# A change to a kernel

A Trainium2 kernel in raw Bass. Each change is traced through the code before it is run; then its result is given, and at the end why.

## The inputs

The reference program's inputs, by name, type and shape:

~~~text
x: float32 [16, 256, 256]
ctx_1024: float32 [16, 77, 256]
L0_xattn_Wq: float32 [256, 256]
L0_xattn_bq: float32 [256]
L0_xattn_Wkv: float32 [256, 512]
L0_xattn_bkv: float32 [512]
L0_xattn_Wp: float32 [256, 256]
L0_xattn_bp: float32 [256]
L0_ffn_ln_g: float32 [256]
L0_ffn_ln_b: float32 [256]
L0_ffn_router_w: float32 [256, 8]
L0_ffn_eg: float32 [8, 256]
L0_ffn_eb: float32 [8, 256]
L0_ffn_W1: float32 [8, 256, 1024]
L0_ffn_b1: float32 [8, 1024]
L0_ffn_W2: float32 [8, 256, 1024]
L0_ffn_b2: float32 [8, 1024]
L0_ffn_Wo: float32 [8, 1024, 256]
L0_ffn_bo: float32 [8, 256]
~~~

## The kernel

This version passes the check below. Parts that the changes do not touch are left out, as marked.

~~~python
from contextlib import ExitStack
import numpy as np
import concourse.bass as bass
from concourse import mybir
from concourse.alu_op_type import AluOpType as ALU
F32 = mybir.dt.float32
F32R = mybir.dt.float32r
BF16 = mybir.dt.bfloat16
I32 = mybir.dt.int32
U32 = mybir.dt.uint32
ACTF = mybir.ActivationFunctionType
AXX = mybir.AxisListType.X
P = 128
BATCH, SEQ, D = 16, 256, 256
CTX = 77
HEADS, HD = 16, 16
# ... lines 17 to 20 left out
TOKENS = BATCH * SEQ
NT = TOKENS // P
PAIRS = NT // 2
DC = D // P
HC = HIDDEN // P
HPC = HEADS // DC
HPB = HPC // 2
HALF = HPB * HD
# ... lines 29 to 96 left out
    after = j + 2 if kinds[0:2] == "HQ" else j + 1
# ... lines 98 to 151 left out
PR, ZR = 4, 5
MV = 4
SCALE = 1.0 / float(np.sqrt(HD))
FIRST_ROUND, OVERLAP = -5, NT
LAST_ROUND = NT + 8
LATE_GATES = PAIRS - 3
SCORES_OF_BATCH = 8
KEY_PIECES = 3 * HPC
def misc_turns():
    order = []
    for i in range(FIRST_ROUND, LAST_ROUND + 1):
        even, nb = i % 2 == 0, i // 2 + 1
        batch = 0 <= nb < BATCH
        uses = [("attn", i - 2)] if 0 <= i - 2 < NT else []
        uses += [("k", nb // 2)] if batch and even and nb % 2 == 0 else []
        uses += [("v", nb)] if batch and even else []
        uses += [("q", nb)] if batch and not even else []
        uses += [("logits", i - 5)] if 0 <= i - 5 < NT else []
        uses += [("proj", i - 2)] if 0 <= i - 2 < NT else []
        uses += [("place", i // 2 - 4)] if even and 0 <= i // 2 - 4 < PAIRS else []
        uses += [("xn", i + 3)] if 0 <= i + 3 < NT else []
        uses += [("xf", i - 4)] if 0 <= i - 4 < NT else []
        uses += [("rows", 0), ("rows", 1)] if i == NT - 2 else []
        order += [(i, u) for u in uses]
    turns, last, side = {}, [None, None], 0
    for i, u in order:
        side = 1 if i >= OVERLAP + LAG else 1 - side
        turns[u] = (side, last[side])
        last[side] = u
    return turns, last
def build(nc, a, out):
    with ExitStack() as ctx:
        scope = [ctx]
        def sb(name, shape, dt=F32):
            return scope[-1].enter_context(nc.sbuf_tensor(name, shape, dt))
        def sem(name):
            return ctx.enter_context(nc.semaphore(name))
        def sems(name, n):
            return [sem(f"{name}{i}") for i in range(n)]
        z_rows = nc.dram_tensor("z_rows", [EXPERTS * CAP, ZW], F32, kind="Internal").ap()
        v_flat = nc.dram_tensor("v_flat", [BATCH, KEYS, VW], F32, kind="Internal").ap()
        f_const, f_bv, f_rows, f_wk, f_wv, f_wq, f_wp, f_router = (
            sem(n) for n in ("f_const", "f_bv", "f_rows", "f_wk", "f_wv", "f_wq", "f_wp",
                             "f_router"))
        f_x, f_ctx = sems("f_x", XR), sems("f_ctx", 2)
        f_kblocks, f_vstore, f_vload = (sems(n, 2) for n in ("f_kblocks", "f_vstore", "f_vload"))
        f_x1, f_put = sems("f_x1_", 3), sems("f_put", ZR)
        f_dump, f_pad, f_scatter = sem("f_dump"), sem("f_pad"), sem("f_scatter")
        f_raw, f_whole = sems("f_raw", 3), sems("f_whole", 2)
        f_par, f_zg = sems("f_par", PR), sems("f_zg", 2)
        (bq_ready, setup_ready, half_ready, zeros_ready, ones_ready, mv_ready, blocks_ready) = (
            sem(n) for n in ("bq_ready", "setup_ready", "half_ready", "zeros_ready",
                             "ones_ready", "mv_ready", "blocks_ready"))
        (x_summed, x_var, xn_made, xb_made, x1_made, x1_summed, x1_var, y_made,
         xf_part, xf_made, xf_summed, xf_var, z_made, rstd_step, rstd_made) = (
# ... lines 207 to 215 stand in the diff
            sem(n) for n in ("k_out", "k_high", "xn_t_out", "q_out", "q_high",
                             "exp_made", "probs_t_out", "attn_t_out", "xf_t_out", "logits_out"))
        (k_mm, v_mm, xn_t_mm, q_mm, scores_mm, probs_t_mm, values_mm, attn_t_mm, proj_mm,
         xf_t_mm, logits_mm, place_mm) = (
            sem(n) for n in ("k_mm", "v_mm", "xn_t_mm", "q_mm", "scores_mm",
                             "probs_t_mm", "values_mm", "attn_t_mm", "proj_mm", "xf_t_mm",
                             "logits_mm", "place_mm"))
        (picked, chosen_made, both_made, cum_made, gap_made, gap_exp, gate_sum_made, g1_made,
         g2_made, marked, place_read, slot_made, totals_out, table_step, early_known, pads_known,
         full_known, half_known, quarter_known) = (
            sem(n) for n in ("picked", "chosen_made", "both_made", "cum_made", "gap_made",
                             "gap_exp", "gate_sum_made", "g1_made", "g2_made", "marked",
                             "place_read", "slot_made", "totals_out", "table_step",
                             "early_known", "pads_known", "full_known", "half_known",
                             "quarter_known"))
        (w_high, w_low, rows_t_mm, rows_scaled, rows_high, rows_low, gate_mm, up_mm, down_mm,
         gate_out, gate_clipped, silu_made, hid_made, hid_clipped, hid_high, hid_low, y_added,
         y_clipped, y_scaled, last_mm, last_added, last_clipped, first_found, part_gates, gate_known, token_kept) = (
            sem(n) for n in ("w_high", "w_low", "rows_t_mm", "rows_scaled", "rows_high",
                             "rows_low", "gate_mm", "up_mm", "down_mm", "gate_out",
                             "gate_clipped", "silu_made", "hid_made", "hid_clipped", "hid_high",
                             "hid_low", "y_added", "y_clipped", "y_scaled", "last_mm", "last_added", "last_clipped",
                             "first_found",
                             "part_gates", "gate_known", "token_kept"))
        banks = [ctx.enter_context(nc.psum_tensor(f"bank{i}", [P, 512], F32)) for i in range(8)]
        const = sb("const", [P, C_END])
        ident = const[:, C_IDENT:C_IDENT + P]
        iota = const[:, C_IOTA:C_IOTA + P]
        half = sb("half", [P, 3])
        no_sums = sb("no_sums", [1, EXPERTS])
        silu_loaded = sb("silu_loaded", [P, 1])
        count1 = sb("count1", [1, EXPERTS])
        count2 = sb("count2", [1, EXPERTS])
        over = sb("over", [1, EXPERTS, 16])
        (n_full1, end1, start1, taken1, halves, rest, pairs, end2, start2, taken2, left, end3,
         start3, row0, quarters, odd, end4, start4, taken4, last_row) = (
             sb(n, [1, EXPERTS]) for n in (
             "n_full1", "end1", "start1", "taken1", "halves", "rest", "pairs", "end2", "start2",
             "taken2", "left", "end3", "start3", "row0", "quarters", "odd", "end4", "start4",
             "taken4", "last_row"))
        begun = sb("begun", [1, MAX_HALF, EXPERTS])
        ended = sb("ended", [1, MAX_HALF, EXPERTS])
        row_in = sb("row_in", [1, MAX_HALF, EXPERTS])
        expert_f = sb("expert_f", [1, MAX_HALF])
        tables = {}
        for name, n in (("early", N_EARLY), ("full", N_LATE), ("half", MAX_HALF),
                        ("quarter", N_QUARTER)):
            tables[name] = (sb(f"{name}_expert", [1, n], I32), sb(f"{name}_row", [1, n], I32))
        tile_count = sb("tile_count", [1, 1], I32)
        pad_at = sb("pad_at", [1, EXPERTS], I32)
        par = [sb(f"par{i}", [P, X_END]) for i in range(PR)]
        bo_row = [sb(f"bo_row{i}", [P, D]) for i in range(PR)]
        is_first = sb("is_first", [P, 2, 4])
        gate = [sb(f"gate{i}", [P, 4]) for i in range(4)]
        token = [sb(f"token{i}", [P, 4], I32) for i in range(4)]
# ... lines 271 to 287 left out
        xn_t = [sb(f"xn_t{i}", [P, DC, SEQ]) for i in range(2)]
        q_t = sb("q_t", [P, DC, SEQ])
# ... lines 290 to 292 left out
        k_lo = [part[0][:, 2, :, :].rearrange("p c n -> p (c n)")[
            :, 0:DC * 2 * HPB * CTX].rearrange("p (m g h k) -> p m g h k", m=DC, g=2, h=HPB)
                for part in (wh, wl)]
        q_parts = [sb(f"q_parts{i}", [P, DC, 2, SEQ], F32R) for i in range(2)]
# ... lines 297 to 315 left out
        z = [sb(f"z{i}", [P, 2, ZW]) for i in range(ZR)]
# ... lines 317 to 332 left out
        both = sb("both", [P, NT, EXPERTS], BF16)
# ... lines 334 to 352 left out
        misc_read = {"attn": lambda i: (attn_t_out, i + 1),
                     "q": lambda b: (q_out, 2 * b + 2), "proj": lambda i: (x1_made, i + 1),
                     "xn": lambda i: (xn_t_out, i + 1), "logits": lambda i: (logits_out, i + 1),
                     "k": lambda b: (k_out, 2 * b + 2), "v": lambda b: (v_added, b + 1),
# ... lines 357 to 376 left out
        def puts(s, upto):
            return 64 * ((upto - s + ZR - 1) // ZR)
# ... lines 379 to 392 left out
        def sync_program(e):
# ... lines 394 to 403 left out
            def spread_keys(b):
                e.wait_ge(k_low, b // 2 + 1)
# ... lines 406 to 409 left out
                for h in range(HPC):
                    g, j = divmod(h, HPB)
                    part = slice(h * HD, (h + 1) * HD)
                    other = slice((1 - g) * HALF + j * HD, (1 - g) * HALF + (j + 1) * HD)
                    for rows_of, dst, w in ((part, k_hi, 0), (other, k_hi, 0), (part, k_lo, 1)):
                        e.dma_start(dst[b % 2][rows_of, :, g, j, :].bitcast(F32),
                                    k_parts[part, w, :, b % 2, :].bitcast(F32)).then_inc(
                                        f_kblocks[b % 2], 16)
            def store_values(b):
                e.wait_ge(v_added, b + 1)
                e.dma_start(v_flat[b].rearrange("(h k) d -> k h d", h=HEADS),
                            v_sb[b % 2][:, :, :]).then_inc(f_vstore[b % 2], 16)
            def load_values(b):
                e.wait_ge(f_vstore[b % 2], 16 * (b // 2 + 1))
                if b >= 2:
                    e.wait_ge(v_spread, 6 * (b - 1))
# ... lines 426 to 517 left out
            def wait_puts(upto):
                for s, fl in enumerate(f_put):
                    e.wait_ge(fl, puts(s, upto))
# ... lines 521 to 589 left out
                    e.wait_ge(fl, 16 * N_QUARTER)
                for s, fl in enumerate(f_par):
                    e.wait_ge(fl, 32 * ((tiles - s + PR - 1) // PR))
                for s, fl in enumerate(f_zg):
                    e.wait_ge(fl, 16 * ((tiles - s + 1) // 2))
                e.wait_ge(f_scatter, 16 * SUB0[tiles])
            for j in range(2, 4):
                tile(j)
            e.wait_ge(half_known, 1)
            count = e.value_load(tile_count[0:1, 0:1], min_val=MIN_TILES, max_val=MAX_TILES)
            tiles_from(e, 4, count, tile, ending)
        def pool_program(e):
            steps, kept = [0], [0]
            def stepped(instruction):
                steps[0] += 1
                instruction.then_inc(rstd_step, 1)
                e.wait_ge(rstd_step, steps[0])
            def make_xf(i):
                e.wait_ge(y_made, i + 1)
                if i == 0:
                    e.wait_ge(f_rows, 32)
                if i >= XFR:
                    e.wait_ge(xf_t_mm, i - XFR + 1)
                    e.wait_ge(z_made, i - XFR + 1)
                e.tensor_tensor(xf[i % XFR][:, :], y[i % 2][:, :], g_row, ALU.mult).then_inc(
                    xf_part, 1)
                e.wait_ge(xf_part, i + 1)
                e.tensor_tensor(xf[i % XFR][:, :], xf[i % XFR][:, :], b_row, ALU.add).then_inc(
                    xf_made, 1)
            def roots(r):
                q = r % MV
                if 0 <= r + 5 < NT:
                    e.wait_ge(x_var, r + 6)
                if 0 <= r - 2 < NT:
                    e.wait_ge(x1_var, r - 1)
                if 0 <= r - 4 < NT:
                    e.wait_ge(xf_var, r - 3)
                stepped(e.tensor_tensor(root[:, :], mv[:, q, :, 1], const[:, C_ADD:C_ADD + 3],
                                        ALU.add))
                stepped(e.tensor_tensor(root[:, :], root[:, :], half[:, :], ALU.pow))
                late = r - MV
                if 0 <= late + 5 < NT:
                    e.wait_ge(xn_made, late + 6)
                if 0 <= late - 2 < NT:
                    e.wait_ge(y_made, late - 1)
                if 0 <= late - 4 < NT:
                    e.wait_ge(z_made, late - 3)
                stepped(e.tensor_tensor(
                    scale[:, q, :, :], root[:, :].unsqueeze(1).broadcast_to([P, 2, 3]),
                    const[:, C_SIGN:C_SIGN + 6].rearrange("p (s k) -> p s k", s=2), ALU.mult))
                e.tensor_tensor(shift[:, q, :], mv[:, q, :, 0], scale[:, q, 1, :],
                                ALU.mult).then_inc(rstd_made, 1)
            def add_bp(i):
                if i == 0:
                    e.wait_ge(f_wp, 32)
# ... lines 645 to 650 stand in the diff
                    e.wait_ge(values_mm, 2 * b - 2)
                vm = const[:, C_VMASK:C_VMASK + KB * BLOCK_HEADS].rearrange(
                    "p (i j) -> p i j", i=KB)
                for j in range(BLOCK_HEADS):
                    for parts, lo, hi in ((P, 0, KB - 1), (TAIL, KB - 1, KB)):
                        e.tensor_tensor(
                            v_blocks[b % 2][0:parts, lo:hi, j, :], v_rep[b % 2][0:parts, lo:hi, :],
                            vm[0:parts, lo:hi, j:j + 1].broadcast_to([parts, hi - lo, VW]),
                            ALU.mult).then_inc(v_spread, 1)
            def put_rows(p):
                e.wait_ge(slot_made, p + 1)
                e.wait_ge(g2_made, min(p, LATE_GATES) + 1)
                e.wait_ge(marked, 2 * p + 2)
                e.wait_ge(z_made, 2 * p + 2)
                for t in range(2):
                    for k in range(2):
                        e.indirect_dma_start(
                            out=z_rows, out_offset=bass.IndirectOffsetOnAxis(
                                ap=slot[:, 2 * p + t, k:k + 1], axis=0),
                            in_=z[p % ZR][:, t, :], in_offset=None,
                            bounds_check=EXPERTS * CAP - 1, oob_is_err=True).then_inc(
                                f_put[p % ZR], 16)
            for i in range(2):
                for blocks in (k_hi, k_lo):
                    e.memset(blocks[i][:, :, :, :, :].bitcast(F32), 0.0).then_inc(blocks_ready, 1)
            e.memset(half[:, :], -0.5).then_inc(half_ready, 1)
            e.memset(zeros[:, :], 0.0).then_inc(zeros_ready, 1)
            for i in range(2):
                e.memset(v_sb[i][:, :, HD:VW], 1.0).then_inc(ones_ready, 1)
            e.memset(mv[:, :, :, :], 1.0).then_inc(mv_ready, 1)
            e.wait_ge(half_ready, 1)
            e.wait_ge(mv_ready, 1)
            e.wait_ge(f_const, 32)
            def keep(j):
                n, info = SUBS[j], zg[j % 2]
                e.wait_ge(f_zg[j % 2], 16 * (j // 2 + 1))
                e.wait_ge(f_par[j % PR], 32 * (j // PR + 1))
                if j >= 4:
                    e.wait_ge(f_scatter, 16 * SUB0[j - 3])
                    e.wait_ge(y_scaled, SUB0[j - 3])
                e.tensor_copy(token[j % 4][:, 0:n], info[:, 0:n, Z_TOKEN].bitcast(I32)).then_inc(
                    token_kept, 1)
                if j:
                    e.wait_ge(gate_known, j)
                e.tensor_scalar(is_first[:, 0, 0:n], info[:, 0:n, Z_FIRST],
                                par[j % PR][:, X_E:X_E + 1], None, ALU.is_equal).then_inc(
                                    first_found, 1)
                e.tensor_scalar(is_first[:, 1, 0:n], info[:, 0:n, Z_FIRST],
                                par[j % PR][:, X_E:X_E + 1], 1.0, ALU.is_equal,
                                ALU.subtract).then_inc(first_found, 1)
                e.wait_ge(first_found, 2 * j + 2)
                for k, col in enumerate((Z_G1, Z_G2)):
                    e.tensor_tensor(is_first[:, k, 0:n], is_first[:, k, 0:n], info[:, 0:n, col],
                                    ALU.mult).then_inc(part_gates, 1)
                e.wait_ge(part_gates, 2 * j + 2)
                e.tensor_tensor(gate[j % 4][:, 0:n], is_first[:, 0, 0:n], is_first[:, 1, 0:n],
                                ALU.subtract).then_inc(gate_known, 1)
            def scatter(j):
                if j == 0:
                    e.wait_ge(f_dump, 16 * (ROW_HALF // P))
                    for s, fl in enumerate(f_x1):
                        e.wait_ge(fl, 16 * ((NT - s + 2) // 3))
                e.wait_ge(token_kept, j + 1)
                for s in range(SUBS[j]):
                    e.wait_ge(y_scaled, SUB0[j] + s + 1)
                    if j and s == 0:
                        e.wait_ge(f_scatter, 16 * SUB0[j])
                    e.indirect_dma_start(
                        out=out, out_offset=bass.IndirectOffsetOnAxis(
                            ap=token[j % 4][:, s:s + 1], axis=0),
                        in_=yo[j % 2][:, s, :], in_offset=None, bounds_check=ROWS - 1,
                        oob_is_err=True, compute_op=ALU.add).then_inc(f_scatter, 16)
            for i in range(FIRST_ROUND, LAST_ROUND + 1):
                if 0 <= i - 3 < NT:
                    make_xf(i - 3)
                if i % 2 and 0 <= i // 2 + 1 < BATCH:
                    spread_values(i // 2 + 1)
                if i <= NT + 3:
# ... lines 729 to 734 stand in the diff
                if i == NT + 4:
                    put_rows(LATE_GATES - 2)
                    put_rows(LATE_GATES - 1)
                    keep(0)
            for p in range(LATE_GATES, PAIRS):
                put_rows(p)
            def tile(j, more=True):
                if more:
                    keep(j + 1)
                if j:
                    scatter(j - 1)
            def ending(tiles):
                scatter(tiles - 1)
            for j in range(2):
                tile(j)
            e.wait_ge(half_known, 1)
            count = e.value_load(tile_count[0:1, 0:1], min_val=MIN_TILES, max_val=MAX_TILES)
            tiles_from(e, 2, count, tile, ending)
        def act_program(e):
            def keys(t):
                ps = misc_of("k", t)
                e.wait_ge(k_mm, t + 1)
                if t:
                    e.wait_ge(k_low, t)
                    for fl in f_kblocks:
                        e.wait_ge(fl, 16 * KEY_PIECES * t)
                else:
                    e.wait_ge(f_const, 32)
                for m in range(DC):
                    e.activation(k_t[:, m, :, :].rearrange("p s k -> p (s k)"),
                                 ps[:, 2 * m * CTX:2 * (m + 1) * CTX], ACTF.Identity,
                                 bias=qk_bias[:, DC + m:DC + m + 1]).then_inc(k_out, 1)
                e.wait_ge(k_out, 2 * t + 2)
                e.activation(k_parts[:, 0, :, :, :], k_t[:, :, :, :], ACTF.Copy).then_inc(k_high, 1)
            def xn_t_copy(i):
                b, s = divmod(i, 2)
                e.wait_ge(xn_t_mm, i + 1)
                if b >= 2:
                    e.wait_ge(q_mm, b - 1)
                e.activation(xn_t[b % 2][:, :, s * P:(s + 1) * P],
                             misc_of("xn", i)[:, 0:DC * P].rearrange("p (c k) -> p c k", c=DC),
                             ACTF.Copy).then_inc(xn_t_out, 1)
            def queries(b):
                ps = misc_of("q", b)
# ... lines 779 to 784 stand in the diff
                    e.activation(q_t[:, m, :], ps[:, m * SEQ:(m + 1) * SEQ], ACTF.Identity,
                                 bias=bq_scaled[:, m:m + 1], scale=SCALE).then_inc(q_out, 1)
                e.wait_ge(q_out, 2 * b + 2)
                if b >= 2:
                    e.wait_ge(scores_mm, SCORES_OF_BATCH * (b - 1))
                for g in range(2):
                    part = slice(g * HALF, (g + 1) * HALF)
                    e.activation(q_parts[b % 2][part, :, g, :], q_t[part, :, :],
                                 ACTF.Copy).then_inc(q_high, 1)
            def exp_scores(i, m):
                e.wait_ge(less_max, 4 * i + 2 * m + 2)
                part = probs[i % 2][:, m * HPC:(m + 1) * HPC, :]
                e.activation(part, part, ACTF.Exp).then_inc(exp_made, 1)
            def probs_t_copy(i, g):
                ps = trans_bank[(3 * i + g) % 2]
                e.wait_ge(probs_t_mm, 3 * i + g + 1)
                if i >= 2 and g == 0:
                    e.wait_ge(values_mm, i - 1)
                k0 = 4 * g
                if g < 2:
                    e.activation(probs_t[i % 2][:, k0:k0 + 4, :],
                                 ps[:, :].rearrange("p (j k) -> p j k", k=P),
                                 ACTF.Copy).then_inc(probs_t_out, 1)
                else:
                    e.activation(probs_t[i % 2][:, k0, :], ps[:, 0:P], ACTF.Copy)
                    e.activation(probs_t[i % 2][0:TAIL, k0 + 1, :], ps[0:TAIL, P:2 * P],
                                 ACTF.Copy).then_inc(probs_t_out, 1)
            def attn_t_copy(i):
                e.wait_ge(attn_t_mm, i + 1)
                if i >= 2:
                    e.wait_ge(proj_mm, i - 1)
                e.activation(attn_t[i % 2][:, :, :],
                             misc_of("attn", i)[:, 0:DC * P].rearrange("p (c k) -> p c k", c=DC),
                             ACTF.Copy).then_inc(attn_t_out, 1)
            def xf_t_copy(i):
                e.wait_ge(xf_t_mm, i + 1)
                if i >= 2:
                    e.wait_ge(logits_mm, i - 1)
                e.activation(xf_t[i % 2][:, :, :],
                             misc_of("xf", i)[:, 0:DC * P].rearrange("p (c k) -> p c k", c=DC),
                             ACTF.Copy).then_inc(xf_t_out, 1)
            def logits_copy(i):
                e.wait_ge(logits_mm, i + 1)
                if i >= 2:
                    e.wait_ge(best_index, i - 1)
                e.activation(logits[i % 2][:, :], misc_of("logits", i)[:, 0:EXPERTS],
                             ACTF.Copy).then_inc(logits_out, 1)
            def make_xn(i):
                r, q = rstd_of(0, i)
                e.wait_ge(rstd_made, r + 6)
                if i >= 2:
                    e.wait_ge(xn_t_mm, i - 1)
                e.activation(xn[i % 2][:, :], xs[i % XR][:, :], ACTF.Identity,
                             bias=shift[:, q, 0:1], scale=scale[:, q, 0, 0:1]).then_inc(xn_made, 1)
            def make_y(i):
# ... lines 840 to 845 left out
            def make_z(i):
# ... lines 847 to 849 left out
                if p >= ZR and t == 0:
                    e.wait_ge(f_put[p % ZR], puts(p % ZR, p - ZR + 1))
                e.activation(z[p % ZR][:, t, 0:D], xf[i % XFR][:, :], ACTF.Identity,
                             bias=shift[:, q, 2:3], scale=scale[:, q, 0, 2:3]).then_inc(z_made, 1)
            def mark(p):
                e.wait_ge(picked, p + 1)
                if p >= ZR:
                    e.wait_ge(f_put[p % ZR], puts(p % ZR, p - ZR + 1))
                e.activation(z[p % ZR][:, :, Z_TOKEN].bitcast(I32),
                             const[:, C_TOKEN + 2 * p:C_TOKEN + 2 * p + 2], ACTF.Copy).then_inc(
                                 marked, 1)
                e.activation(z[p % ZR][:, :, Z_FIRST], pick[p % 2][:, :, 0], ACTF.Copy).then_inc(
                    marked, 1)
            def gate_exp(p0, p1):
                e.wait_ge(gap_made, p1)
                part = gates[:, 2 * p0:2 * p1]
                e.activation(part, part, ACTF.Exp).then_inc(gap_exp, 1)
# ... lines 867 to 982 left out
            def drain_rest(i):
# ... lines 984 to 989 left out
                if i % 2 == 0 and p < PAIRS:
                    if p < LATE_GATES:
                        gate_exp(p, p + 1)
                    if p == PAIRS - 1:
                        gate_exp(LATE_GATES, PAIRS)
                    if p in (LATE_GATES - 1, PAIRS - 1):
# ... lines 996 to 1048 left out
            for j in range(2):
                tile(j)
            e.wait_ge(half_known, 1)
            count = e.value_load(tile_count[0:1, 0:1], min_val=MIN_TILES, max_val=MAX_TILES)
            tiles_from(e, 2, count, tile, ending)
        def dve_program(e):
            steps = [0]
            def stepped(instruction):
                steps[0] += 1
                instruction.then_inc(table_step, 1)
                e.wait_ge(table_step, steps[0])
            def softmax_input(i, m):
                if m == 0 and i >= 2:
                    e.wait_ge(probs_t_mm, 3 * (i - 1))
                u0 = 4 * i + 2 * m
                for g in range(2):
                    u = u0 + g
                    hs = slice(m * HPC + g * HPB, m * HPC + (g + 1) * HPB)
                    view = score_bank[u % 3][:, 0:HPB * CTX].rearrange("p (h k) -> p h k", h=HPB)
                    e.wait_ge(scores_mm, u + 1)
                    e.tensor_reduce(maxes[i % 2][:, hs], view, AXX, ALU.max).then_inc(max_found, 1)
                for g in range(2):
                    u = u0 + g
                    hs = slice(m * HPC + g * HPB, m * HPC + (g + 1) * HPB)
                    view = score_bank[u % 3][:, 0:HPB * CTX].rearrange("p (h k) -> p h k", h=HPB)
                    e.wait_ge(max_found, u + 1)
                    e.tensor_tensor(probs[i % 2][:, hs, :], view,
                                    maxes[i % 2][:, hs].unsqueeze(2).broadcast_to([P, HPB, CTX]),
                                    ALU.subtract).then_inc(less_max, 1)
            def low_keys(t):
                e.wait_ge(k_high, t + 1)
                e.tensor_tensor(k_parts[:, 1, :, :, :], k_t[:, :, :, :],
                                k_parts[:, 0, :, :, :].bitcast(F32), ALU.subtract).then_inc(
                                    k_low, 1)
            def mv_free(r):
                if r - MV >= FIRST_ROUND:
                    e.wait_ge(rstd_made, r - MV + 6)
            def xf_sums(i):
                e.wait_ge(xf_made, i + 1)
                e.bn_stats(stats[:, 2, i % MV, :], xf[i % XFR][:, :]).then_inc(xf_summed, 1)
            def xf_variance(i):
                r, q = rstd_of(2, i)
                e.wait_ge(xf_summed, i + 1)
                mv_free(r)
                e.bn_aggr(mv[:, q, 2, :], stats[:, 2, i % MV, :]).then_inc(xf_var, 1)
            def make_x1(i):
                e.wait_ge(proj_mm, i + 1)
                e.wait_ge(xb_made, i + 1)
                if i >= 3:
                    e.wait_ge(f_x1[i % 3], 16 * (i // 3))
                    e.wait_ge(y_made, i - 2)
                e.tensor_tensor(x1[i % 3][:, :], misc_of("proj", i)[:, 0:D], xs[i % XR][:, :],
                                ALU.add).then_inc(x1_made, 1)
            def low_queries(b):
                for g in range(2):
# ... lines 1104 to 1111 stand in the diff
                e.bn_stats(stats[:, 1, i % MV, :], x1[i % 3][:, :]).then_inc(x1_summed, 1)
            def x1_variance(i):
                r, q = rstd_of(1, i)
                e.wait_ge(x1_summed, i + 1)
                mv_free(r)
                e.bn_aggr(mv[:, q, 1, :], stats[:, 1, i % MV, :]).then_inc(x1_var, 1)
            def x_sums(i):
                e.wait_ge(f_x[i % XR], 16 * (i // XR + 1))
                e.bn_stats(stats[:, 0, i % MV, :], xs[i % XR][:, :]).then_inc(x_summed, 1)
            def x_variance(i):
                r, q = rstd_of(0, i)
                e.wait_ge(x_summed, i + 1)
                mv_free(r)
                e.bn_aggr(mv[:, q, 0, :], stats[:, 0, i % MV, :]).then_inc(x_var, 1)
            def normalized(i):
                view = value_bank[:, 0:HEADS * VW].rearrange("p (h d) -> p h d", h=HEADS)
                e.wait_ge(values_mm, i + 1)
                e.reciprocal(recip[i % 2][:, :].unsqueeze(2), view[:, :, HD:VW]).then_inc(
                    recip_made, 1)
                e.wait_ge(recip_made, i + 1)
                if i >= 2:
                    e.wait_ge(attn_t_mm, i - 1)
                e.tensor_tensor(attn[i % 2][:, :].rearrange("p (h d) -> p h d", h=HEADS),
                                view[:, :, 0:HD],
                                recip[i % 2][:, :].unsqueeze(2).broadcast_to([P, HEADS, HD]),
                                ALU.mult).then_inc(attn_made, 1)
            def best_experts(i):
                p, t = divmod(i, 2)
                e.wait_ge(logits_out, i + 1)
                e.max(best[:, i, :], logits[i % 2][:, :]).then_inc(best_made, 1)
                e.wait_ge(best_made, i + 1)
                if t == 0 and p >= 2:
                    e.wait_ge(picked, p - 1)
                e.max_index(best_idx[p % 2][:, t, :], best[:, i, :], logits[i % 2][:, :]).then_inc(
                    best_index, 1)
            def add_value_bias(b):
                e.wait_ge(v_mm, b + 1)
                if b == 0:
                    e.wait_ge(f_bv, 16)
                    e.wait_ge(ones_ready, 2)
                if b >= 2:
                    e.wait_ge(f_vstore[b % 2], 16 * (b // 2))
                e.tensor_tensor(v_sb[b % 2][:, :, 0:HD],
                                misc_of("v", b)[0:CTX, 0:D].rearrange("k (h d) -> k h d", h=HEADS),
                                bv_row[0:CTX, :].rearrange("k (h d) -> k h d", h=HEADS),
                                ALU.add).then_inc(v_added, 1)
            def route(p):
                t0 = slice(2 * p, 2 * p + 2)
                if p >= 2:
                    e.wait_ge(marked, 2 * p - 2)
                e.wait_ge(best_index, 2 * p + 2)
                e.tensor_copy(pick[p % 2][:, :, :], best_idx[p % 2][:, :, 0:2]).then_inc(picked, 1)
                e.tensor_tensor(gates[:, t0], best[:, t0, 1], best[:, t0, 0],
                                ALU.subtract).then_inc(gap_made, 1)
                e.wait_ge(picked, p + 1)
# ... lines 1167 to 1198 left out
            def gate_norm(p0, p1):
                e.wait_ge(gap_exp, min(p0, LATE_GATES) + 1)
                for p in range(p0, p1):
                    if p >= ZR:
                        e.wait_ge(f_put[p % ZR], puts(p % ZR, p - ZR + 1))
                e.tensor_scalar(gate_sum[:, 2 * p0:2 * p1], gates[:, 2 * p0:2 * p1], 1.0, None,
                                ALU.add).then_inc(gate_sum_made, 1)
                e.wait_ge(gate_sum_made, min(p0, LATE_GATES) + 1)
                for p in range(p0, p1):
                    e.reciprocal(z[p % ZR][:, :, Z_G1], gate_sum[:, 2 * p:2 * p + 2]).then_inc(
                        g1_made, 1)
                for p in range(p0, p1):
                    e.wait_ge(g1_made, p + 1)
                    mul = e.tensor_tensor(z[p % ZR][:, :, Z_G2], gates[:, 2 * p:2 * p + 2],
                                          z[p % ZR][:, :, Z_G1], ALU.mult)
                mul.then_inc(g2_made, 1)
            def span(dst_n, dst_end, dst_start):
                stepped(e.tensor_tensor_scan(dst_end[:, :], dst_n[:, :], no_sums[:, :], 0.0, ALU.add,
                                             ALU.add))
                stepped(e.tensor_tensor(dst_start[:, :], dst_end[:, :], dst_n[:, :], ALU.subtract))
# ... lines 1219 to 1224 left out
            def spread_slots(n, end, start):
# ... lines 1226 to 1231 left out
                stepped(e.tensor_tensor(begun[:, 0:n, :], begun[:, 0:n, :], ended[:, 0:n, :],
                                        ALU.subtract))
# ... lines 1234 to 1264 left out
            def count_halves():
# ... lines 1266 to 1269 left out
                stepped(e.scalar_tensor_tensor(odd[:, :], halves[:, :], float(ROW_HALF),
                                               count2[:, :], ALU.mult, ALU.subtract))
                stepped(e.tensor_scalar(odd[:, :], odd[:, :], float(P), None, ALU.is_ge))
                stepped(e.scalar_tensor_tensor(quarters[:, :], halves[:, :], 2.0, odd[:, :],
                                               ALU.mult, ALU.subtract))
# ... lines 1275 to 1277 left out
                stepped(e.tensor_tensor(halves[:, :], halves[:, :], taken4[:, :], ALU.subtract))
# ... lines 1279 to 1282 left out
            def full_table():
                spread_slots(N_LATE, end2, start2)
                taken_by(taken2, N_LATE)
                stepped(e.tensor_tensor(row0[:, :], taken1[:, :], start2[:, :], ALU.subtract))
# ... lines 1287 to 1289 left out
            def half_table():
# ... lines 1291 to 1297 left out
                stepped(e.scalar_tensor_tensor(row0[:, :], taken2[:, :], 2.0, start3[:, :], ALU.mult,
                                               ALU.subtract))
# ... lines 1300 to 1322 left out
            def round_ops(i):
# ... lines 1324 to 1334 left out
                if not even and 0 <= p < PAIRS:
                    if p < LATE_GATES:
                        gate_norm(p, p + 1)
                    elif p == PAIRS - 1:
                        gate_norm(LATE_GATES, PAIRS)
# ... lines 1340 to 1376 left out
            def low_weights(j, w, c, more=True):
# ... lines 1378 to 1381 left out
                e.tensor_tensor(wl[q][:, w, c, :], raw[w][:, c, :], wh[q][:, w, c, :].bitcast(F32),
                                ALU.subtract).then_inc(w_low, 1)
            def low_rows(j):
# ... lines 1385 to 1388 left out
                e.tensor_tensor(xl[j % 2][:, :, 0:n], xa[:, :, 0:n],
                                xh[j % 2][:, :, 0:n].bitcast(F32), ALU.subtract).then_inc(
# ... lines 1391 to 1417 left out
            def low_hidden(n):
# ... lines 1419 to 1421 left out
                e.tensor_tensor(hl[n % (HR - 1)][:, :], hid[n % 3][:, :],
                                hh[n % HR][:, :].bitcast(F32), ALU.subtract).then_inc(hid_low, 1)
            def finish_tile(j):
                n = SUBS[j]
                e.wait_ge(down_mm, UNIT0[j + 1])
                if j == 1:
                    for s, fl in enumerate(f_put):
                        e.wait_ge(fl, puts(s, PAIRS))
# ... lines 1430 to 1453 left out
                at_low = rows_at(j)[3]
                for u in range(UNITS[j]):
                    n = UNIT0[j] + u
                    if more and u == at_low:
                        low_rows(j + 1)
                    if u:
                        for piece in splits(j, u - 1, more):
                            low_weights(*piece, more)
                    elif j:
                        for piece in splits(j - 1, UNITS[j - 1] - 1):
                            low_weights(*piece)
                    late(n, UNIT0[j + 1])
                    if not more and u == CLOSE_AT:
                        finish_tile(j - 1)
                        clip_out(j - 1)
                    clip_gate(n)
                    if more and u == LAG - 1 and j:
                        finish_tile(j - 1)
                    if outputs_after(j, u) is not None:
                        clip_out(outputs_after(j, u))
                    if j == 0:
                        round_ops(OVERLAP + u)
                        if u == UNITS[0] - 1:
                            count_halves()
                    if j == 1 and u == 0:
                        full_table()
                    if j == 1 and u == 2:
                        half_table()
                    if j == 2 and u == 2:
                        quarter_table()
            def ending(tiles):
                j = tiles - 1
                late(UNIT0[tiles], UNIT0[tiles])
                late(UNIT0[tiles] + 1, UNIT0[tiles])
                e.wait_ge(f_scatter, 16 * SUB0[j - 1])
                for s in range(SUBS[j]):
                    rows = yo[j % 2][:, s, :]
                    e.wait_ge(last_mm, s + 1)
                    e.tensor_tensor(rows, last_bank(j, s)[:, 0:D], bo_row[j % PR][:, :],
                                    ALU.add).then_inc(last_added, 1)
                    e.wait_ge(last_added, s + 1)
                    e.tensor_scalar(rows, rows, CLIP_OUT, -CLIP_OUT, ALU.min, ALU.max).then_inc(
                        last_clipped, 1)
            for j in range(2):
                tile(j)
            count = e.value_load(tile_count[0:1, 0:1], min_val=MIN_TILES, max_val=MAX_TILES)
            tiles_from(e, 2, count, tile, ending)
        def pe_program(e):
            def claim(name, i):
                bank, before = misc[name, i]
                if before:
                    e.wait_ge(*misc_read[before[0]](before[1]))
                return misc_bank[bank]
            def scores(i, m):
                b, s = divmod(i, 2)
# ... lines 1509 to 1514 stand in the diff
                        e.wait_ge(less_max, u0 + g - 2)
                    for k, ks in enumerate((k_hi, k_lo)):
                        mm = e.matmul(score_bank[(u0 + g) % 3][:, 0:HPB * CTX],
                                      q_parts[b % 2][:, m, g, s * P:(s + 1) * P],
                                      ks[b % 2][:, m, g, :, :].rearrange("p h k -> p (h k)"),
                                      start=(k == 0), stop=(k == 1))
                    mm.then_inc(scores_mm, 1)
            def transpose_probs(i, g):
                v = 3 * i + g
                ps = trans_bank[v % 2]
                flat = probs[i % 2][:, :, :].rearrange("p h k -> p (h k)")
                if g == 0:
                    e.wait_ge(exp_made, 2 * i + 2)
                if v >= 2:
                    e.wait_ge(probs_t_out, v - 1)
                for j, k in enumerate(range(4 * g, min(4 * g + 4, KB))):
                    size = P if k < KB - 1 else TAIL
                    mm = e.transpose(ps[0:size, j * P:(j + 1) * P], flat[:, k * P:k * P + size],
                                     ident)
                mm.then_inc(probs_t_mm, 1)
            def transpose_attn(i):
                ps = claim("attn", i)
                e.wait_ge(attn_made, i + 1)
                for c in range(DC):
                    mm = e.transpose(ps[:, c * P:(c + 1) * P], attn[i % 2][:, c * P:(c + 1) * P],
                                     ident)
                mm.then_inc(attn_t_mm, 1)
            def queries(b):
                ps = claim("q", b)
                e.wait_ge(xn_t_out, 2 * b + 2)
                if b == 0:
                    e.wait_ge(f_wq, 16)
                for m in range(DC):
                    for c in range(DC):
                        mm = e.matmul(ps[:, m * SEQ:(m + 1) * SEQ], wq[:, c, m * P:(m + 1) * P],
                                      xn_t[b % 2][:, c, :], start=(c == 0), stop=(c == DC - 1))
                mm.then_inc(q_mm, 1)
            def project(i):
                ps = claim("proj", i)
                e.wait_ge(attn_t_out, i + 1)
                if i == 0:
                    e.wait_ge(f_wp, 32)
                for c in range(DC):
                    mm = e.matmul(ps[:, 0:D], attn_t[i % 2][:, c, :], wp[:, c, :], start=(c == 0),
                                  stop=(c == DC - 1))
                mm.then_inc(proj_mm, 1)
            def transpose_xn(i):
                ps = claim("xn", i)
                e.wait_ge(xn_made, i + 1)
                for c in range(DC):
                    mm = e.transpose(ps[:, c * P:(c + 1) * P], xn[i % 2][:, c * P:(c + 1) * P],
                                     ident)
                mm.then_inc(xn_t_mm, 1)
            def twice(at, moving):
                size, n = moving.shape
# ... lines 1570 to 1574 left out
            def values(i):
                b = i // 2
                if i:
                    e.wait_ge(attn_made, i)
                if i % 2 == 0:
                    e.wait_ge(v_spread, 6 * (b + 1))
# ... lines 1581 to 1671 left out
            def round_second(i):
                if NT - 2 <= i < NT:
                    e.wait_ge(less_max, 4 * i)
# ... lines 1675 to 1692 left out
            def transpose_rows(j, cols):
                e.wait_ge(f_zg[j % 2], 16 * (j // 2 + 1))
                for c in cols:
                    if j == 0:
                        claim("rows", c)
                    elif j == 1:
                        e.wait_ge(less_max, 4 * NT)
# ... lines 1700 to 1710 left out
            def up(n, w, ps, free, done):
                j, u = UNIT_OF[n]
                cols = WIDTH if TYPES[j] == "F" else ROW_HALF
                if n == 0:
                    e.wait_ge(less_max, 4 * NT)
# ... lines 1716 to 1747 left out
            def down(n, more=True):
                j, u = UNIT_OF[n]
                q = split_before(j) % 2
                if u == 0:
                    if j:
                        e.wait_ge(y_added, YBANK0[j])
                    else:
                        e.wait_ge(attn_made, NT)
# ... lines 1756 to 1810 left out
            e.wait_ge(less_max, 4 * NT - 2)
# ... lines 1812 to 1852 left out
def kernel(**inputs):
# ... lines 1854 to 1898 left out
    return r.results[0]["out_rows"][0:TOKENS].reshape(BATCH, SEQ, D)
~~~

## The check

Each version is built for the chip and then run in the instruction-level simulator with its race detector on. The run must end, and the outputs must be finite and agree with the reference within bounds. A version can fail by a data race, a semaphore race, a deadlock, NaN or inf, wrong values, a read of memory that it has not written, or a refusal by the build. The simulator fills memory that was never written with NaN and refuses most reads of bytes that still belong to an earlier tile.

## Change 1, to the kernel above

~~~diff
--- before.py
+++ after.py
@@ -207,9 +207,9 @@
             sem(n) for n in ("x_summed", "x_var", "xn_made", "xb_made", "x1_made",
                              "x1_summed", "x1_var", "y_made", "xf_part", "xf_made",
                              "xf_summed", "xf_var", "z_made", "rstd_step", "rstd_made"))
-        (k_low, q_low, v_added, v_spread, max_found, less_max, recip_made, attn_made, best_made,
+        (k_low, q_low, q_late, v_added, v_spread, max_found, less_max, recip_made, attn_made, best_made,
          best_index) = (
-            sem(n) for n in ("k_low", "q_low", "v_added", "v_spread", "max_found", "less_max",
+            sem(n) for n in ("k_low", "q_low", "q_late", "v_added", "v_spread", "max_found", "less_max",
                              "recip_made", "attn_made", "best_made", "best_index"))
         (k_out, k_high, xn_t_out, q_out, q_high, exp_made, probs_t_out, attn_t_out,
          xf_t_out, logits_out) = (
@@ -645,6 +645,14 @@
                 e.wait_ge(xn_made, i + 1)
                 e.tensor_tensor(xs[i % XR][:, :], xs[i % XR][:, :], bp_row, ALU.add).then_inc(
                     xb_made, 1)
+            def late_queries(b):
+                for g in range(2):
+                    part = slice(g * HALF, (g + 1) * HALF)
+                    other = slice((1 - g) * HALF, (2 - g) * HALF)
+                    e.wait_ge(q_high, 2 * b + g + 1)
+                    e.tensor_tensor(q_parts[b % 2][other, :, g, P:SEQ], q_t[part, :, P:SEQ],
+                                    q_parts[b % 2][part, :, g, P:SEQ].bitcast(F32),
+                                    ALU.subtract).then_inc(q_late, 1)
             def spread_values(b):
                 e.wait_ge(f_vload[b % 2], 32 * (b // 2 + 1))
                 if b >= 2:
@@ -729,6 +737,8 @@
                     roots(i)
                 if 0 <= i < NT:
                     add_bp(i)
+                if 0 <= i < NT and i % 2 == 0:
+                    late_queries(i // 2)
                 p = i // 2 - 5
                 if i % 2 == 0 and 0 <= p < LATE_GATES - 2:
                     put_rows(p)
@@ -779,6 +789,7 @@
                 e.wait_ge(q_mm, b + 1)
                 if b:
                     e.wait_ge(q_low, 2 * b)
+                    e.wait_ge(q_late, 2 * b)
                 else:
                     e.wait_ge(bq_ready, 1)
                 for m in range(DC):
@@ -1104,8 +1115,8 @@
                     part = slice(g * HALF, (g + 1) * HALF)
                     other = slice((1 - g) * HALF, (2 - g) * HALF)
                     e.wait_ge(q_high, 2 * b + g + 1)
-                    e.tensor_tensor(q_parts[b % 2][other, :, g, :], q_t[part, :, :],
-                                    q_parts[b % 2][part, :, g, :].bitcast(F32),
+                    e.tensor_tensor(q_parts[b % 2][other, :, g, 0:P], q_t[part, :, 0:P],
+                                    q_parts[b % 2][part, :, g, 0:P].bitcast(F32),
                                     ALU.subtract).then_inc(q_low, 1)
             def x1_sums(i):
                 e.wait_ge(x1_made, i + 1)
@@ -1509,6 +1520,8 @@
                 if s == 0 and m == 0:
                     e.wait_ge(q_low, 2 * b + 2)
                     e.wait_ge(f_kblocks[b % 2], 16 * KEY_PIECES * (b // 2 + 1))
+                if s == 1 and m == 0:
+                    e.wait_ge(q_late, 2 * b + 2)
                 u0 = 4 * i + 2 * m
                 for g in range(2):
                     if u0 + g >= 3:
~~~

### Trace

1. The hunks, in order.
- Hunk 1 adds the semaphore `q_late`.
- Hunk 2 adds `late_queries(b)` to `pool_program`: per `g`, a GpSimd subtract that reads `q_t[part, :, P:SEQ]` and `q_parts[b % 2][part, :, g, P:SEQ]`, writes `q_parts[b % 2][other, :, g, P:SEQ]`, waits on `q_high`, and increments `q_late`.
- Hunk 3 calls `late_queries(i // 2)` in even Pool rounds `0 <= i < NT`, after `add_bp(i)`.
- Hunk 4 adds `wait_ge(q_late, 2 * b)` to ScalarE `queries(b)` for `b > 0`.
- Hunk 5 narrows DVE `low_queries` to columns `0:P`.
- Hunk 6 adds `wait_ge(q_late, 2 * b + 2)` to PE `scores` at `s == 1 and m == 0`.

2. Numbers. TOKENS = 4096, NT = 32, DC = 2, HPC = 8, HPB = 4, HALF = 64, SEQ = 256. `q_parts` is `[128, 2, 2, 256]` in F32R, and `q_t` is `[128, 2, 256]` in F32. Even rounds 0 to 30 give b = 0 to 15, two increments each. After batch b, `q_late` is 2b + 2, at most 32. PE waits for 2, 4, up to 32 at tiles i = 1, 3, up to 31. ScalarE waits for 2 at b = 1 and 30 at b = 15. Every value is reached, and one engine makes all the increments. The semaphores add up to 148, against the 256 on the core, of which some are reserved.

3. Is every byte that `scores` reads still written? For g = 0, ScalarE writes partitions 0:64 of slot g = 0 over all 256 columns. DVE writes partitions 64:128 at columns 0:128, and Pool writes them at 128:256. For g = 1 the halves swap. PE reads `q_parts[b % 2][:, m, g, s * P:(s + 1) * P]`: s = 0 takes the DVE columns after `q_low >= 2 * b + 2`, and s = 1 takes the Pool columns after `q_late >= 2 * b + 2`. The m = 1 matmuls of the same tile have no `q_low` or `q_late` wait of their own. The lines that call `scores` are left out; `u0 = 4 * i + 2 * m` counts m = 0 ahead of m = 1 on the same PE queue. No column is left without a writer.

4. Are the Pool reads ordered after their writers? `q_high` rises once per g in ScalarE `queries`, after `e.wait_ge(q_out, 2 * b + 2)`. For b = 0 Pool waits for 1 and 2, for b = 7 for 15 and 16, for b = 15 for 31 and 32. So both `q_t` and the high part are complete before Pool reads them.

5. Can ScalarE overwrite what Pool still reads? `q_t` is a single buffer. `queries(b)` writes it after `wait_ge(q_late, 2 * b)`, which is the completion of both Pool subtracts of batch b − 1. The same wait covers Pool's reads of `q_parts[b % 2]` from batch b − 2, whose count 2b − 2 is lower.

6. Can Pool overwrite what PE still reads? Pool's write for batch b lands on the low part of batch b − 2. ScalarE raises `q_high` for batch b only after `e.wait_ge(scores_mm, SCORES_OF_BATCH * (b - 1))`. Each tile gives 2 × 2 = 4 increments, so a batch gives 8, matching the constant. At b = 2 the value 8 covers tiles 0 and 1. Pool waits on `q_high` and inherits that order.

7. Do the two Pool subtracts, or Pool and its neighbours, touch common bytes? The g = 0 subtract works in slot 0 and the g = 1 subtract in slot 1, and `q_t` is only read. ScalarE's g = 1 copy writes slot 1 while Pool's g = 0 subtract writes slot 0. DVE and Pool are split by columns. `add_bp` before it writes `xs`, and `put_rows` after it reads `z` and `slot`; neither shares a tensor with `late_queries`.

8. Can the new waits close a cycle? `misc_turns` places `("q", nb)` in odd round i with nb = i // 2 + 1, so batch b's query matmul is in round 2b − 1 (b = 0 in round −1). Pool waits for `q_high` in round 2b, one round later. ScalarE's wait for `q_late >= 2 * b` needs Pool round 2b − 2, which is earlier than round 2b − 1. Ahead of it in that Pool round stand `make_xf(2b − 5)`, `roots(2b − 2)` and `add_bp(2b − 2)`, whose `xn_made` comes four rounds before. `("attn", i - 2)` puts tile 2b + 1's attention in round 2b + 3, so its scores come earlier. The PE lines that place `scores` are left out. The guard `less_max >= 4 * i` in `round_second(i)` and the two-round lag of `attn` fit scores of tile i near round i, which puts tile 2b + 1 after Pool round 2b. The ScalarE `q_high` copies need `scores_mm >= 8(b − 1)`, which needs `q_late` for batch b − 2 from round 2b − 4. The printed lines show each new wait pointing at an earlier round.

9. Are the operands legal on GpSimd? All three are in SBUF, so the ban on PSUM does not apply. The two inputs start on the same partition (0 for g = 0, 64 for g = 1), each with dims [64, 2, 128]. Two things are new for this engine.
- The output starts on the other half: inputs 0:64 to output 64:128, and the reverse. The Trainium skill's "GPSIMD Engine Reference" states that core k works on partitions 16k to 16k + 15 for ordinary compute and that `tensor_tensor` keeps each core on its own 16. That page leaves open whether the count runs from each operand's start, and it names no build check on differing start partitions. Both starts are multiples of 32.
- The output is F32R, with no `bitcast(F32)`. Pool's other write into such tiles, the `memset` of `k_hi` and `k_lo`, goes through `.bitcast(F32)`. On a GpSimd compute write of float32r, the Trainium skill does not say.
Neither point follows to a refusal from the printed lines, and neither is closed by them. Both stay open as risk.

10. Values. The subtract is the same fp32 difference `q_t − high` as on DVE, stored in the same place. With the same conversion on write, the scores do not change.

11. Weighing. Coverage, the counts and the read and write orders close in steps 3 to 7, and step 8 finds no cycle. No fault is certain. The possible ones rank as follows: a build refusal of the shifted or F32R GpSimd output would be met first, then a deadlock through the unprinted round order. The riskiest new access is Pool's read of the single `q_t` against the next batch's ScalarE write, closed by `e.wait_ge(q_late, 2 * b)`. The forecast is a pass, with the refusal as the main doubt.

Verdict before the run: it passes the check (chance of passing: 64 in 100).

### Result

The version failed with a data race.

~~~text
RaceCondition: Serialization hazard (Pool instruction with Q7 core 4 writing SBUF partitions 64-79 then Pool instruction with Q7 core 0 writing SBUF partitions 64-79): the earlier instruction is Pool instruction #45 and engine Pool is only synchronized with Pool instructions through #43 when the current instruction issues; two Q7 cores both reading, or both writing, the same 16 SBUF partitions at the same time can corrupt data and hang the Pool engine (seen on trn2 hardware). Make the Pool engine wait for the earlier instruction's completion before it issues the current one.
Earlier instruction:
I-2568 :  PL TensorTensor wait:S[xn_made]>=1 out=[dt.float32@xs0_set:[[256, 128], [1, 256]]] in=[dt.float32@xs0_set:[[256, 128], [1, 256]], dt.float32@rows_set+256:[[1024, 128], [1, 256]]] op=AluOpType.add  update:S[xb_made]++1
Current instruction:
I-2570 :  PL TensorTensor wait:S[q_high]>=1 out=[dt.float32r@q_parts0_set+65664:[[1024, 64], [512, 2], [1, 128]]] in=[dt.float32@q_t_set+128:[[512, 64], [256, 2], [1, 128]], dt.float32@q_parts0_set+128:[[1024, 64], [512, 2], [1, 128]]] op=AluOpType.subtract  update:S[q_late]++1
~~~

## Trying a fix

The earlier instruction, Pool #45, is `add_bp(0)`: it writes all of `xs`, so core 4 writes partitions 64-79. The current one is `late_queries(0)` at g = 0. Its output starts at partition 64, and cores count from the operand's start, so core 0 writes 64-79. It waits only for `q_high`; Pool knows its own work through #43. The call added after `add_bp(i)` sets this off. At g = 1 the inputs start at 64 and clash likewise with the reads of `add_bp`. The reverse clash follows: nothing holds `spread_values(1)` behind the shifted pair. A repair needs a completion wait on each side. The two subtracts use disjoint partitions for reads and for writes, so none is needed between them. After `add_bp(2 * b)`, `xb_made` is 2b + 1; after the pair, `q_late` is 2b + 2.

~~~diff
--- before.py
+++ after.py
@@ -647,4 +647,5 @@
                     xb_made, 1)
             def late_queries(b):
+                e.wait_ge(xb_made, 2 * b + 1)
                 for g in range(2):
                     part = slice(g * HALF, (g + 1) * HALF)
@@ -654,4 +655,5 @@
                                     q_parts[b % 2][part, :, g, P:SEQ].bitcast(F32),
                                     ALU.subtract).then_inc(q_late, 1)
+                e.wait_ge(q_late, 2 * b + 2)
             def spread_values(b):
                 e.wait_ge(f_vload[b % 2], 32 * (b // 2 + 1))
~~~

Waiting for `xb_made` covers the last full-width Pool instruction and those queued before it; waiting for `q_late` holds every later one behind the shifted pair. Both counts come from Pool instructions already issued, so the waits add no cycle of their own: 1 and 2 at b = 0, 31 and 32 at b = 15. What remains is whatever the first fault hid: the unprinted place of `scores` could close a cycle, or the F32R write on Pool could alter values. A pass is likelier. Chance of passing: 77 in 100.

The patched version failed with a data race.

~~~text
RaceCondition: Serialization hazard (Pool instruction with Q7 core 4 reading SBUF partitions 64-79 then Pool instruction with Q7 core 0 reading SBUF partitions 64-79): the earlier instruction completes at semaphore $129 >= 64 and engine Pool has only waited for $129 >= 0 when the current instruction issues; two Q7 cores both reading, or both writing, the same 16 SBUF partitions at the same time can corrupt data and hang the Pool engine (seen on trn2 hardware). Make the Pool engine wait for the earlier instruction's completion before it issues the current one.
Earlier instruction:
[cut]
~~~

### A second try, on top of the first

The first fault is gone, but the first patch ordered only compute instructions. The message, cut before its listings, now names an earlier Pool instruction that completes at semaphore $129 >= 64, of which Pool has waited for 0. That fits a DMA: `put_rows(0)` issues four, each adding 16 to `f_put[0]`, and is likely the one meant. It reads `slot` over 128 partitions, core 4 reading 64-79. It follows `late_queries(5)` in round 10, so the next shifted reader is `late_queries(6)` at g = 1, whose inputs start at 64 under core 0. `xb_made` counts `add_bp`, and no completion of a DMA. The repair is a wait on `f_put`. Before `late_queries(b)` the newest puts are those of p = b - 6, at `puts(p % ZR, p + 1)`; earlier batches have waited for older ones.

~~~diff
--- before.py
+++ after.py
@@ -648,4 +648,6 @@
             def late_queries(b):
                 e.wait_ge(xb_made, 2 * b + 1)
+                if b >= 6:
+                    e.wait_ge(f_put[(b - 6) % ZR], puts((b - 6) % ZR, b - 5))
                 for g in range(2):
                     part = slice(g * HALF, (g + 1) * HALF)
~~~

At b = 6 the wait is 64 on `f_put[0]`, at b = 11 it is 128 there, and at b = 15 it is 128 on `f_put[4]` for p = 9; each is met by DMAs issued one even round earlier, so no cycle arises. `put_rows(b - 5)` follows the `q_late` wait. The other Pool DMAs, in `scatter`, come after the last shifted pair. The run got past the first rounds, as far as that message can be placed; wrong values remain possible. Chance of passing: 84 in 100.

The patched version passed the check.

The pass bears out the `f_put` reading, likely until then; the patched version was not run on a chip. The patch cures the fault and keeps the split by columns, giving up overlap between Pool's shifted pair and its neighbours. The first forecast's "covers the last full-width Pool instruction and those queued before it" is false for DMAs, whose completion `xb_made` does not show. The `q_late` wait was not tested alone.

## Why change 1 failed

The rule comes from the messages: two Q7 cores must not both read, or both write, the same 16 partitions at once, even in different tensors. Before the change the printed Pool tensor operations started their inputs and output at partition 0, so one core served each group in order.

The second fault follows from the same rule. A DMA issued from Pool counts as a Pool instruction there, but its completion is shown by its own semaphore. A wait on a later compute instruction does not stand in for it.

The Trainium skill's "GPSIMD Engine Reference" states that consecutive Pool instructions do not order the cores, and warns of stale reads. The message reports corruption and hangs on trn2.

The trace in hindsight. Step 7 went wrong. It closed the Pool neighbours with "neither shares a tensor with `late_queries`", assuming that disjoint bytes are enough on GpSimd. The comparison needed was partitions per core, for `add_bp` and for the `put_rows` DMAs of earlier rounds.

Step 9 held the evidence: "inputs 0:64 to output 64:128, and the reverse". It cited the GpSimd page, followed the shift only towards a build refusal, and passed over that page's warning on consecutive Pool instructions. It left open whether the cores are counted from each operand's start; the message shows that they are, so core k does not stay on partitions 16k to 16k + 15 for operands that start at 64. The printed code showed `other` as output against `part` as input, `add_bp(i)` directly ahead, and no Pool wait on `xb_made`, `q_late` or `f_put` around the pair.

Step 8's last sentence, that the printed lines show each new wait pointing at an earlier round, claims too much: the lines that place `scores` are left out, as the step itself says. Step 11's "read and write orders close" is false for Pool and its neighbours. Its ranking holds a refusal and a deadlock but no race, and the access it calls riskiest, Pool's read of `q_t`, is not the one that failed. The counts in steps 2 to 6 hold on recount. The two doubts of step 9, the shifted output and the F32R write, stand unchanged in the patched version, which builds and ends without deadlock.

To carry over. When work moves to GpSimd with an operand that starts at another partition than those of its Pool neighbours, compare it with the Pool instructions before and after it, DMAs included, reads with reads and writes with writes, by partition group and core as well as by tensor. Where two cores meet on one group, check that Pool waits for the earlier instruction's completion, and for a DMA on the DMA's own semaphore.
